# A change to a kernel

A Trainium2 kernel in raw Bass. Each change is traced through the code before it is run; then its result is given, and at the end why.

## The inputs

From the reference program:

~~~python
kernel_name = 'mk_hybrid_d1_jaxref_r8_1a0f43'
~~~

The reference program's inputs, by name, type and shape:

~~~text
L0_attn_a_x: float32 [2, 1024, 256]
L0_attn_a_Wq: float32 [256, 256]
L0_attn_a_Wk: float32 [256, 256]
L0_attn_a_Wv: float32 [256, 256]
L0_attn_a_Wo: float32 [256, 256]
L0_attn_b_attn_norm_w: float32 [256]
L0_attn_b_Wq: float32 [256, 256]
L0_attn_b_Wk: float32 [256, 256]
L0_attn_b_Wv: float32 [256, 256]
L0_attn_b_conv_q: float32 [256, 4]
L0_attn_b_conv_k: float32 [256, 4]
L0_attn_b_conv_v: float32 [256, 4]
L0_attn_b_Wbeta: float32 [32, 256]
L0_attn_b_out_norm_w: float32 [256]
L0_attn_b_Wout: float32 [256, 256]
L0_attn_b_mlp_norm_w: float32 [256]
L0_attn_b_Wgate: float32 [704, 256]
L0_attn_b_Wup: float32 [704, 256]
L0_attn_b_Wdown: float32 [256, 704]
L0_ffn_w_up_q: int32 [1024, 256]
L0_ffn_w_up_scale: float32 [1024, 4]
L0_ffn_b_up: float32 [1024]
L0_ffn_w_up_lora_a: float32 [256, 16]
L0_ffn_w_up_lora_b: float32 [16, 1024]
L0_ffn_w_down_q: int32 [256, 1024]
L0_ffn_w_down_scale: float32 [256, 16]
L0_ffn_b_down: float32 [256]
L0_ffn_w_down_lora_a: float32 [1024, 16]
L0_ffn_w_down_lora_b: float32 [16, 256]
~~~

## The kernel

This version passes the check below. Parts that the changes do not touch are left out, as marked.

~~~python
import concourse.bass as bass
from concourse import mybir
from contextlib import ExitStack
F32 = mybir.dt.float32
BF16 = mybir.dt.bfloat16
I32 = mybir.dt.int32
ACT = mybir.ActivationFunctionType
ALU = mybir.AluOpType
AX = mybir.AxisListType
B, T, D = 2, 1024, 256
H, DK = 32, 8
W = 128
NB = T // W
BT = B * W
KT = D // 128
HH = D // 128
HPH = H // HH
FF = 1024
FT = FF // 128
RANK = 16
QBLK = 64
INTER = 704
IT = (INTER + 127) // 128
TAPS = 4
C = 4
NC_ = W // C
VH = 2
VR = DK // VH
PAIRS_K = [(i, j) for j in range(C - 1) for i in range(j + 1, C)]
KV = DK + VR
# ... lines 31 to 36 stand in the diff
BIG = 1e30
LOG_EXP_SET = "natural_log_exp_and_others"
SILU_SET = "silu_and_others"
LN_EPS, RMS_EPS, L2_MIN2 = 1e-5, 1e-6, 1e-24
HALF = FT // 2
SUB = 32
SPAN = W + SUB
VE = DK + 1
RING = 3
# ... lines 46 to 49 left out
NEXT_AT = {"rstd": 3, "turn": 6, "queries": 8, "keys": 9, "second": 11, "third": 13}
PAIRS_AT = 4
TURN_AT = 20
UPG = HPH // 2
NG = B * HH
def layer_program(nc, a):
    with ExitStack() as ctx:
        def sb(name, shape, dt=F32):
# ... lines 58 to 65 stand in the diff
        lane_o = nc.dram_tensor("lane_o", (B, HH, 128, W), F32, kind="Internal").ap()
        ident = sb("ident", [128, 128])
        ones = sb("ones", [128, 128])
        head_sum = sb("head_sum", [128, 128])
        to_lanes = sb("to_lanes", [128, B * HH, 128])
        identb = sb("identb", [128, 128], BF16)
        nidentb = sb("nidentb", [128, 128], BF16)
        edge_mask = sb("edge_mask", [128, 2 * SUB], BF16)
# ... lines 74 to 76 left out
        wqkv_a = sb("wqkv_a", [128, KT, 3 * D])
        wo_a = sb("wo_a", [128, KT, D])
        wqkv_b = sb("wqkv_b", [128, KT, 3 * D])
        wbeta = sb("wbeta", [128, KT, H * VH])
        wout_b = sb("wout_b", [128, KT, D])
        wgu = sb("wgu", [128, KT, 2 * INTER])
        wdown_b = sb("wdown_b", [128, IT, D])
        norm_w = sb("norm_w", [128, 3, KT])
        conv_w = sb("conv_w", [128, 3, HH, TAPS])
        w_up = sb("w_up", [128, KT, FF])
        w_dn = sb("w_dn", [128, FT, D])
        b_up = sb("b_up", [128, FT])
        b_dn = sb("b_dn", [128, D])
        x_in = sb("x_in", [128, B, D])
        tok = sb("tok", [128, B, D])
        feat = sb("feat", [128, KT, B, W])
        tok_c = sb("tok_c", [128, B, D])
        feat_c = sb("feat_c", [128, KT, B, W])
# ... lines 95 to 106 left out
        rs_o = sb("rs_o", [128, BT])
        x1 = x_in
        x2_ring = sb("x2", [128, 3, B, D])
        z_ring = sb("z", [128, 2, B, D])
        hid = sb("hid", [128, FT, BT])
        hid_c = sb("hid_c", [128, HALF, BT])
        sqk = sb("sqk", [128, 2, HH * BT])
        conv = sb("conv", [128, 3, HH * BT])
        pieces = conv[:].bitcast(BF16).rearrange("p s (a t) -> p (s a) t", a=2).rearrange("p (s j) t -> p s j t", s=2)
        x_next = tok[:]
        tok_next = sqk[:, 0].rearrange("p (b d) -> p b d", b=B)
        q_stack = sb("q_stack", [128, RING, HPH, W], BF16)
        k_stack = sb("k_stack", [128, RING, HPH, 2 * W], BF16)
        v_ext = sb("v_ext", [128, B, 2, H, VE])
        mx = sb("mx", [128, NG, HPH])
        nmx = sb("nmx", [128, HPH])
        mpieces = sb("mpieces", [128, NG, 3, HPH], BF16)
        m_rows = sb("m_rows", [3 * HPH, 2, W], BF16)
# ... lines 125 to 127 left out
        sq = probs[:, 1, 0:D]
        o_rows = tok_c[:].rearrange("p b d -> p (b d)")
        rden = sb("rden", [128, HPH])
        raw = sb("raw", [128, 3, HH, B, TAPS - 1 + W])
        prodk = hid[:].rearrange("p a b -> p (a b)").rearrange("p (h b q c) -> p h b q c", h=HH, b=B, q=NPK + NPQ)
        beta_l = sb("beta_l", [128, W])
        k_l = sb("k_l", [128, DK, W])
        q_l = sb("q_l", [128, DK, W])
# ... lines 136 to 140 left out
        lane_buf = sb("lane_buf", [128, NC_ * VR * C * (DK + 1)])
        first = lane_buf[:].rearrange("p (c v i k) -> p c v i k", v=VR, i=C, k=DK + 1)
        u_l = sb("u_l", [128, NC_, VR, C])
        pair_l = u_l[:].rearrange("p c v i -> p (c v i)").rearrange("p (a c) -> p a c", c=NC_)
        state = sb("state", [128, NC_ + 1, VR, DK, C + 1])
        out_terms = lane_buf[:, 0:VR * W // 2 * (DK + C)].rearrange("p (v c i e) -> p v c i e", v=VR, i=C, e=DK + C)
        o_l = k_l[:].rearrange("p k t -> p (k t)")[:, 0:VR * W].rearrange("p (v c i) -> p v c i", v=VR, i=C)
        o_t = q_l[:, 0:DK // 2].rearrange("p k t -> p (k t)").rearrange("p (h b t) -> p h b t", h=HH, b=B)
        o_n = q_l[:, DK // 2:DK].rearrange("p k t -> p (k t)").rearrange("p (h b t) -> p h b t", h=HH, b=B)
        gate = probs[:, 0].rearrange("p (i t) -> p i t", i=2)
        bank = [ctx.enter_context(nc.psum_tensor(f"bank{i}", [128, 512], F32)) for i in range(8)]
        score_bank = (bank[3], bank[4])
        late_bank = (bank[4], bank[7])
        max_bank = bank[7][:, :].bitcast(BF16)
        early_in = sem("early_in")
        consts_in = sem("consts_in")
        weights_in = sem("weights_in")
        quant_in = sem("quant_in")
        dequantised = sem("dequantised")
        lora_in = sem("lora_in")
        lora_prod = sem("lora_prod")
        lora_added = sem("lora_added")
        consts_cast = sem("consts_cast")
        weights_scaled = sem("weights_scaled")
        zeroed = sem("zeroed")
        pad_out = sem("pad_out")
# ... lines 167 to 190 left out
        pieces_out = sem("pieces_out")
        stacks_in = [sem(f"stacks_in{r}") for r in range(RING)]
# ... lines 193 to 252 left out
        act_ready = sem("act_ready")
        mlp_done = sem("mlp_done")
        x3b_ready = sem("x3b_ready")
        hid_c_done = sem("hid_c_done")
        hid_c_ready = sem("hid_c_ready")
        ffn_c_half = sem("ffn_c_half")
        ffn_c_done = sem("ffn_c_done")
        out_ready = sem("out_ready")
# ... lines 261 to 267 stand in the diff
            (wo_a[:], a["wo_a"].rearrange("(k p) n -> p k n", p=128)),
            (b_up[:], a["b_up"]),
            (b_dn[:], a["b_dn"].broadcast_to([128, D])),
            (conv_w[:], a["conv_w"]),
            (wqkv_b[:], a["wqkv_b"].rearrange("(k p) n -> p k n", p=128)),
            (wbeta[:], a["wbeta"][:, 0, 0:H * VH].rearrange("(k p) n -> p k n", p=128)),
            (norm_w[:], a["norm_w"]),
            (wout_b[:], a["wout_b"].rearrange("(k p) n -> p k n", p=128)),
            (wgu[:], a["wgu"].rearrange("(k p) n -> p k n", p=128)),
        ]
        early = [(ident[:], a["ident"]), (eps[:], a["eps"])]
        consts = [(ones[:], a["ones"]), (head_sum[:], a["head_sum"]),
                  (to_lanes[:], a["to_lanes"]), (edge_mask_f, a["edge_mask"]),
                  (tri_mask_f, a["tri_mask"]), (stack_cols[:], a["stack_cols"])]
        staged = state[:].rearrange("p c v k j -> p (c v k j)").bitcast(I32)
        q_up = staged[:, 0:KT * FF]
        q_dn = staged[:, KT * FF:KT * FF + FT * D]
        s_up = lane_buf[:, 0:KT * FF]
        s_dn = lane_buf[:, KT * FF:KT * FF + FT * D]
        small = u_l[:].rearrange("p c v i -> p (c v i)")
        lora_a_up = small[0:RANK, 0:D]
        lora_b_dn = small[0:RANK, D:2 * D]
        lora_b_up = hid_c[0:RANK].rearrange("p a b -> p (a b)")
        lora_a_dn = hid[0:RANK, 4:8, :].rearrange("p a b -> p (a b)")
        block = ctx.enter_context(nc.Block())
        def terms_of(engine, cs, steps=range(C)):
            qc = q_l[:].rearrange("p k (c i) -> p i c k", i=C)
            n_c = cs.stop - cs.start
            for i in steps:
                for v in range(VR):
                    engine.tensor_tensor(out_terms[:, v, :, i, 0:DK], state[:, cs, v, :, C], qc[:, i, cs, :], ALU.mult)
                last = engine.tensor_tensor(
                    out_terms[:, :, :, i, DK:DK + C],
                    mm_[:, i, :, cs].rearrange("p j (o c) -> p o c j", o=1).broadcast_to([128, VR, n_c, C]),
# ... lines 302 to 307 left out
        def inner_tile(m, i):
            if i < HALF:
                return hid_c[0:m, i]
            return conv[0:m, 2, (i - HALF) * BT:(i - HALF + 1) * BT]
# ... lines 312 to 316 left out
        def _(sp):
            def load_x(n):
                if n >= 2:
                    sp.wait_ge(turned, n * 3 - 3)
                sp.dma_start(x_next, x_v[n:n + 1].rearrange("n p b d -> (n p) b d")).then_inc(x_loaded, 16)
            def load_residual(n):
                sp.wait_ge(x_used, n + 1)
                sp.dma_start(x_in[:], x_v[n:n + 1].rearrange("n p b d -> (n p) b d")).then_inc(x_again, 16)
            def load_stacks(n, g):
# ... lines 326 to 337 stand in the diff
                             .broadcast_to([1, HPH, 2 * W])).then_inc(pad_in[r], 16)
            def next_stacks(n, g):
                sp.wait_ge(scores2, (n * NG + g - RING + 1) * UPG)
                load_stacks(n, g)
                if n == 1 and g < RING:
                    load_pad(1, slot(n, g))
# ... lines 344 to 356 stand in the diff
                             o_l.rearrange("p v c i -> p (v c i)")).then_inc(o_out, 16)
            def outputs_in(n):
                sp.wait_ge(o_out, n * 16 + 16)
                for hh in range(HH):
                    sp.dma_start(o_t[:, hh], lane_o[:, hh].rearrange("b p t -> p b t")).then_inc(o_in, 16)
            def to_lanes_dma(n, after_c):
                def out(s, dst):
                    for hh in range(HH):
                        sp.dma_start(dst[:, hh].rearrange("b p t -> p b t"),
                                     conv[:, s, hh * BT:(hh + 1) * BT].rearrange("p (b t) -> p b t", b=B)
                                     ).then_inc(lanes_out, 16)
                sp.wait_ge(silu_ready, n * 3 + 3)
                out(2, lane_v)
                sp.wait_ge(unit_ready, n * 2 + 1)
                out(0, lane_q)
                sp.wait_ge(unit_ready, n * 2 + 2)
                out(1, lane_k)
                sp.wait_ge(lanes_out, n * 96 + 96)
                if after_c:
                    sp.wait_ge(wout_done, n)
                def into(src, dst):
                    sp.dma_start(dst[:].rearrange("p k t -> p (k t)"),
                                 src.rearrange("b hh (h o d) t -> (b hh h) o (d t)", o=1, d=DK)
                                 .broadcast_to([B * H, VH, DK * W])).then_inc(lanes_in, 16)
                into(lane_k, k_l)
                sp.dma_start(v_l.rearrange("p k t -> p (k t)"),
                             lane_v.rearrange("b hh (h v) t -> (b hh h) (v t)", v=VR)).then_inc(lanes_in, 16)
                into(lane_q, q_l)
            def body(t, scan=True, tail=True, following=True, front=True):
# ... lines 386 to 388 left out
                if front:
                    pieces_to_dram(n + 1)
                    sp.wait_ge(pieces_out, n * 144 + 288)
# ... lines 392 to 399 left out
                if n + 2 < NB:
# ... lines 401 to 403 left out
                if tail:
                    sp.wait_ge(out_ready, t)
                    sp.dma_start(out_v[t - 1:t].rearrange("n p b d -> (n p) b d"), x2(t - 1)
                                 ).then_inc(out_stored, 16)
            for dst, src in early:
                sp.dma_start(dst, src).then_inc(early_in, 16)
            load_x(0)
            for dst, src in consts:
# ... lines 412 to 420 stand in the diff
                sp.dma_start(wdown_b[0:m, i, :], a["wdown_b"][128 * i:128 * i + m, :]).then_inc(weights_in, 16)
# ... lines 422 to 428 stand in the diff
                load_pad(0, g)
            sp.wait_ge(tok_next_ready, 1)
            load_x(1)
            body(-1, scan=False, tail=False)
            body(0, tail=False)
            for t in range(1, NB - 2):
                body(t)
            body(NB - 2, front=False)
            body(NB - 1, following=False, front=False)
            body(NB, scan=False, following=False, front=False)
            sp.wait_ge(out_stored, 16 * NB)
        @block.gpsimd
        def _(pool):
            pool.memset(q_stack[:], 0.0).then_inc(zeroed, 1)
            pool.memset(v_ext[:], 0.0).then_inc(gstep, 1)
            pool.wait_ge(gstep, 1)
            pool.memset(v_ext[:, :, :, :, DK:DK + 1], 1.0).then_inc(zeroed, 1)
# ... lines 446 to 456 left out
            def first_terms(n):
                pool.wait_ge(scanned, n + 1)
                terms_of(pool, slice(0, NC_ // 2)).then_inc(terms_ready, 1)
# ... lines 460 to 473 left out
            def pair_rows(n):
                pool.wait_ge(pairs_copied, n + 1)
                at = NPK
                for i in range(C):
                    last = pool.tensor_copy(mm_[:, i, 0:i + 1, :], pair_l[:, at:at + i + 1, :])
                    at += i + 1
                last.then_inc(pairs_kept, 1)
            def values_til(n):
                pool.wait_ge(tm_ready, n + 1)
                pool.tensor_copy(first[:, :, :, :, DK], til[:, :, :, DK:KV].rearrange("p c i v -> p c v i")
# ... lines 484 to 497 left out
                pool.sem_clear(gstep)
            body(-1, scan=False, tail=False)
            body(0, tail=False)
            for t in range(1, NB - 1):
                body(t)
            body(NB - 1, following=False)
            body(NB, scan=False, following=False)
        @block.scalar
        def _(act):
            nc.scalar.preload_act_table_set(LOG_EXP_SET)
            act.dma_start(wqkv_a[:], a["wqkv_a"].rearrange("(k p) n -> p k n", p=128)).then_inc(early_in, 16)
            act.dma_start(q_up.rearrange("p (k n) -> p k n", k=KT),
                          a["q_up"].rearrange("(k p) n -> p k n", p=128)).then_inc(quant_in, 16)
            act.dma_start(q_dn.rearrange("p (k n) -> p k n", k=FT),
                          a["q_dn"].rearrange("(k p) n -> p k n", p=128)).then_inc(quant_in, 16)
            for half in range(128 // QBLK):
                rows = slice(half * QBLK, (half + 1) * QBLK)
                for scales, name, tiles in ((s_up, "s_up", KT), (s_dn, "s_dn", FT)):
                    src = a[name].rearrange("(k h) n -> h k n", h=128 // QBLK)[half:half + 1]
                    act.dma_start(scales[rows].rearrange("p (k n) -> p k n", k=tiles),
                                  src.broadcast_to([QBLK, tiles, src.shape[2]])).then_inc(quant_in, 16)
            for dst, src in [(lora_a_up, a["lora_a_up"]), (lora_b_dn, a["lora_b_dn"]),
                             (lora_b_up, a["lora_b_up"]), (lora_a_dn, a["lora_a_dn"])]:
                act.dma_start(dst, src).then_inc(lora_in, 16)
# ... lines 522 to 527 left out
            def rsqrt(dst, src, tmp, e, scale):
                done(act.activation(tmp, src, ACT.Ln, bias=eps[:, e:e + 1], scale=scale))
# ... lines 530 to 533 left out
            def turn_next(n):
                act.wait_ge(turned_next, n + 1)
                act.copy(feat_c[:].rearrange("p k b t -> p (k b t)"), bank[7][:]).then_inc(feat_next, 1)
# ... lines 537 to 539 left out
            def turn_a(n, k):
                act.wait_ge(turned, n * 3 + k)
                act.copy(feat[:].rearrange("p k b t -> p (k b t)"), bank[0][:]).then_inc(feat_ready, 1)
            def turn_c(n, k):
                act.wait_ge(turned_c, n * 2 + k)
                act.copy(feat_c[:].rearrange("p k b t -> p (k b t)"), bank[7][:]).then_inc(feat_c_ready, 1)
            def piece_first(n, s, after_p):
# ... lines 547 to 550 left out
                act.copy(pieces[:, s, 0], bank[6 + s][:]).then_inc(piece1, 1)
            def piece_second(n, s):
                act.wait_ge(rest1, n * 2 + s + 1)
                act.copy(pieces[:, s, 1], bank[6 + s][:]).then_inc(piece2, 1)
            def piece_third(n, s):
                act.wait_ge(rest2, n * 2 + s + 1)
                act.copy(pieces[:, s, 2], bank[6 + s][:]).then_inc(piece3, 1)
            def values_out(n):
                act.wait_ge(qkv_done, n * 3 + 3)
                for b in range(B):
                    last = act.copy(v_ext[:, b, 1, :, 0:DK],
                                    bank[6][:, b * D:(b + 1) * D].rearrange("p (h d) -> p h d", d=DK))
                last.then_inc(v_done, 1)
            def max_rows(n, g):
# ... lines 565 to 567 left out
                act.copy(m_rows[:, g % 2], max_bank[0:3 * HPH, 0:W]).then_inc(m_copied, 1)
                act.wait_ge(m_copied, n * NG + g + 1)
                for j in range(3):
                    act.dma_start(q_stack[MROW + j:MROW + j + 1, slot(n, g)], m_rows[j * HPH:(j + 1) * HPH, g % 2, :]
                                  ).then_inc(m_in[slot(n, g)], 16)
            def exp_of(n, u):
                act.wait_ge(scores2, n * N_UNITS + u + 1)
                act.activation(probs[:, u % 2], score_bank[u % 2][:], ACT.Exp,
                               scale=float(DK) ** -0.5).then_inc(exp_done, 1)
            def out_rows(n, g):
# ... lines 578 to 580 left out
                act.copy(o_rows, bank[5][:]).then_inc(o_copied, 1)
            def attention(n, after_p, front):
# ... lines 583 to 606 left out
                done(act.copy(v_ext[:, :, 0, :, 0:DK], v_ext[:, :, 1, :, 0:DK]))
# ... lines 608 to 612 left out
            def relu_a(n, i):
                act.wait_ge(hid_done, n * FT + i + 1)
                act.activation(hid[:, i, :], bank[1 + i % 2][:, 0:BT], ACT.Relu,
                               bias=b_up[:, i:i + 1]).then_inc(hid_ready, 1)
            def norms_z(n):
# ... lines 618 to 621 left out
                rsqrt(rstd[:], lnv[:], lnt[:], 1, 1.0 / D).then_inc(sq_rstd, 1)
# ... lines 623 to 629 left out
            def raw_of(n, s):
                act.wait_ge(projb_done, n * 4 + s + 2)
                for hh in range(HH):
                    last = act.copy(raw[:, s, hh, :, TAPS - 1:],
                                    bank[1 + s][:, hh * BT:(hh + 1) * BT].rearrange("p (b t) -> p b t", b=B))
# ... lines 635 to 648 left out
            def pairs_out(n):
                act.wait_ge(pairs_done, n + 1)
                act.copy(pair_l.rearrange("p a c -> p (a c)"), bank[6][:]).then_inc(pairs_copied, 1)
# ... lines 652 to 654 left out
            def output_rstd(n):
                act.wait_ge(oss_done, n + 1)
                rsqrt(rs_o[:], bank[6][:, 0:BT], rs_o[:], 1, 1.0 / D).then_inc(ors_ready, 1)
            def y_stats(n):
# ... lines 659 to 661 left out
                rsqrt(rstd_y[:], lnv_y[:], lnt_y[:], 1, 1.0 / D).then_inc(rstd_y_ready, 1)
            def y_scale(n):
                act.wait_ge(rstd_y_ready, n + 1)
                act.wait_ge(o_turned, min(n + 3, NB) * NG)
# ... lines 666 to 668 left out
            def gate_of(n, i):
# ... lines 670 to 673 left out
                act.activation(gate[0:m, i % 2], late_bank[i % 2][0:m, 0:BT], ACT.Silu).then_inc(gate_ready, 1)
# ... lines 675 to 677 left out
            def relu_c(n, i):
# ... lines 679 to 681 left out
                act.activation(hid_c[:, i % HALF, :], late_bank[i % 2][:, 0:BT], ACT.Relu,
                               bias=b_up[:, i:i + 1]).then_inc(hid_c_ready, 1)
            def body(t, scan=True, tail=True, following=True, front=True):
# ... lines 685 to 689 left out
                elif scan:
# ... lines 691 to 741 left out
                    nc.scalar.preload_act_table_set(LOG_EXP_SET)
                    l2_norms(n)
                if tail:
                    for i in range(HALF, FT):
                        relu_c(s, i)
                if scan:
                    if not following:
                        output_squares(t)
                        output_rstd(t)
                    y_stats(t)
                act.sem_clear(astep)
            act.wait_ge(early_in, 16 * (len(early) + 1))
            norm_next(0)
            turn_next(0)
            for s in range(2):
                piece_first(0, s, False)
            for s in range(2):
                piece_second(0, s)
            for s in range(2):
                piece_third(0, s)
            act.wait_ge(zeroed, 6)
            values_out(0)
            act.wait_ge(weights_in, 16 * (len(plain) + IT))
# ... lines 765 to 769 left out
            for t in range(1, NB - 2):
                body(t)
            body(NB - 2, front=False)
            body(NB - 1, following=False, front=False)
            body(NB, scan=False, following=False, front=False)
        MAX_AT = {}
        for step, (dn, *vs) in PASS1.items():
            for at, v in enumerate(vs):
                MAX_AT[4 * (step - BEGIN) + 1 + 2 * at] = (dn, v + (0 if dn else DONE_EARLY * UPG))
        PIECES_AT = {4 * (18 - BEGIN) + k: (0, 3, k) for k in range(4)}
        OUT_AT = {4 * (step - BEGIN) + 2: g for g, step in enumerate((11, 19, 27))}
        CUTS = N_UNITS + 1 - BEGIN, 28, 29, NC_
        @block.vector
        def _(dve):
# ... lines 784 to 795 left out
            def variance(src, st, m_v, ready):
                for b in range(B):
                    last = dve.bn_stats(st[:, b], src[:, b])
# ... lines 799 to 802 left out
            def subtract_scale(src, dst, m_v, rs, rs_sem, rs_count):
                dve.wait_ge(rs_sem, rs_count)
                for b in range(B):
                    last = dve.tensor_scalar(dst[:, b], src[:, b], m_v[:, b, 0:1], rs[:, b:b + 1],
                                             ALU.subtract, ALU.mult)
                return last
            def normalise(src, dst, st, m_v, rs, ready, rs_sem, rs_count):
                variance(src, st, m_v, ready)
                return subtract_scale(src, dst, m_v, rs, rs_sem, rs_count)
# ... lines 812 to 839 left out
            def out_scale(n, g):
# ... lines 841 to 845 left out
                done(dve.reciprocal(rden[:], ov[:, :, DK]))
                dve.tensor_tensor(
                    tok[:, b, hh * 128:(hh + 1) * 128].rearrange("p (h d) -> p h d", d=DK), ov[:, :, 0:DK],
                    rden[:].rearrange("p (h o) -> p h o", o=1).broadcast_to([128, HPH, DK]),
# ... lines 850 to 871 left out
            def convolve(n, s, front):
                dve.wait_ge(raw_ready, n * 3 + s + 1)
                if front and s == 0:
                    dve.wait_ge(pieces_out, n * 144 + 288)
                for tap in range(TAPS):
                    for hh in range(HH):
                        src = raw[:, s, hh, :, tap:tap + W]
                        dst = conv[:, s, hh * BT:(hh + 1) * BT].rearrange("p (b t) -> p b t", b=B)
                        w = conv_w[:, s, hh, tap:tap + 1]
                        if tap == 0:
                            last = dve.tensor_scalar(dst, src, w, None, ALU.mult)
                        else:
                            last = dve.scalar_tensor_tensor(out=dst, in0=src, scalar=w, in1=dst,
# ... lines 885 to 899 left out
            def products(n, hh):
                if hh == 0:
                    dve.wait_ge(unit_ready, n * 2 + 2)
                kk = conv[:, 1, hh * BT:(hh + 1) * BT].rearrange("p (b c i) -> p b i c", b=B, i=C)
                qq = conv[:, 0, hh * BT:(hh + 1) * BT].rearrange("p (b c i) -> p b i c", b=B, i=C)
                at = 0
                for j in range(C - 1):
                    m = C - 1 - j
                    last = dve.tensor_tensor(prodk[:, hh, :, at:at + m, :], kk[:, :, j + 1:C],
                                             kk[:, :, j:j + 1].broadcast_to([128, B, m, NC_]), ALU.mult)
                    at += m
                for i in range(C):
                    m = i + 1
                    last = dve.tensor_tensor(prodk[:, hh, :, at:at + m, :], kk[:, :, 0:m],
                                             qq[:, :, i:i + 1].broadcast_to([128, B, m, NC_]), ALU.mult)
                    at += m
                last.then_inc(prod_ready, 1)
            def til_first(n):
                dve.wait_ge(lanes_in, n * 48 + 48)
                dve.wait_ge(beta_ready, n + 1)
                for src, width, lo in ((k_l, DK, 0), (v_l, VR, DK)):
                    last = dve.scalar_tensor_tensor(
                        out=til[:, :, :, lo:lo + width].rearrange("p c i k -> p k (c i)"), in0=src[:], scalar=-1.0,
                        in1=beta_l[:].rearrange("p (o t) -> p o t", o=1).broadcast_to([128, width, W]),
                        op0=ALU.mult, op1=ALU.mult)
                mark(last)
            def pair_scale(n):
                dve.wait_ge(pairs_copied, n + 1)
                bc = beta_l[:].rearrange("p (c i) -> p i c", i=C)
                at = 0
                for j in range(C - 1):
                    m = C - 1 - j
                    last = dve.scalar_tensor_tensor(out=pair_l[:, at:at + m, :], in0=pair_l[:, at:at + m, :], scalar=-1.0,
                                                    in1=bc[:, j + 1:C], op0=ALU.mult, op1=ALU.mult)
                    at += m
                mark(last)
                done(dve.tensor_copy(state[:, 0, :, :, C], state[:, NC_, :, :, C]))
            def til_column(n, j):
                m = C - 1 - j
                at = PAIRS_K.index((j + 1, j))
                g = pair_l[:, at:at + m, :].rearrange("p i (c o) -> p c i o", o=1).broadcast_to([128, NC_, m, KV])
                done(dve.tensor_tensor(tmp_til[:, :, 0:m], g, til[:, :, j:j + 1].broadcast_to([128, NC_, m, KV]), ALU.mult))
# ... lines 942 to 948 left out
            def between(n, at, before, front):
                if at in PIECES_AT:
                    dn, g, step = PIECES_AT[at]
                    before = max_piece(n + dn, g, step, before)
                if at in MAX_AT:
                    dn, u = MAX_AT[at]
                    if front or not dn:
                        max_unit(n + dn, u)
                if at in OUT_AT:
                    out_scale(n, OUT_AT[at])
                return before
            def scan(n, lo, hi, following, front):
# ... lines 961 to 965 left out
                for c in range(lo, hi):
                    at = mark(dve.tensor_tensor(
                        first[:, c, :, :, 0:DK],
                        state[:, c, :, :, C].rearrange("p v (o k) -> p v o k", o=1).broadcast_to([128, VR, C, DK]),
                        til[:, c:c + 1, :, 0:DK].broadcast_to([128, VR, C, DK]), ALU.mult))
                    if following:
                        other = between(n + 1, 4 * c, other, front)
                    dve.wait_ge(vstep, at)
                    at = mark(dve.tensor_reduce(u_l[:, c], first[:, c], AX.X, ALU.add))
                    if following:
                        other = between(n + 1, 4 * c + 1, other, front)
                    dve.wait_ge(vstep, at)
                    at = mark(dve.tensor_tensor(
                        state[:, c, :, :, 0:C],
                        u_l[:, c].rearrange("p v (o i) -> p v o i", o=1).broadcast_to([128, VR, DK, C]),
                        kc[:, c:c + 1].broadcast_to([128, VR, DK, C]), ALU.mult))
                    if following:
                        other = between(n + 1, 4 * c + 2, other, front)
                    dve.wait_ge(vstep, at)
                    at = mark(dve.tensor_reduce(state[:, c + 1, :, :, C], state[:, c], AX.X, ALU.add))
                    if following:
                        other = between(n + 1, 4 * c + 3, other, front)
                    dve.wait_ge(vstep, at)
                    if (c + 1) * (DK + 1) >= NC_ // 2 * (DK + C) > c * (DK + 1):
                        dve.nop().then_inc(scanned, 1)
                return other
            def reduce_terms(half):
                cs = slice(half * NC_ // 2, (half + 1) * NC_ // 2)
# ... lines 994 to 998 left out
            def second_terms(i, before):
                if i == 0:
                    dve.wait_ge(vstep, before)
                return mark(terms_of(dve, slice(NC_ // 2, NC_), range(i, i + 1)))
# ... lines 1003 to 1016 left out
            def act_of(n, i):
                m = inner[i][1]
                dve.wait_ge(gate_ready, n * IT + i + 1)
                if i == HALF and n + 3 < NB:
                    dve.wait_ge(pieces_out, n * 144 + 576)
                dve.tensor_tensor(inner_tile(m, i), late_bank[i % 2][0:m, BT:2 * BT], gate[0:m, i % 2],
# ... lines 1023 to 1034 left out
            def body(t, has_scan=True, tail=True, following=True, front=True):
# ... lines 1036 to 1050 left out
                else:
                    other = None
                    for at in range(4 * CUTS[0] if following else 0):
                        other = between(n, at, other, front)
# ... lines 1055 to 1116 left out
                    if not following:
                        output_norm(t)
                    y_of(t)
                if following:
                    units(n)
                    products(n, 0)
                    products(n, 1)
                if tail:
                    result(s)
                dve.sem_clear(vstep)
            dve.nop().then_inc(x_used, 1)
            dve.wait_ge(early_in, 16 * (len(early) + 1))
            norm_next_vars(0)
            dve.tensor_scalar(nidentb[:], ident[:], -1.0, None, ALU.mult).then_inc(nident_ready, 1)
# ... lines 1131 to 1137 stand in the diff
            dve.wait_ge(consts_in, 16 * len(consts))
            dve.tensor_copy(identb[:], ident[:])
            dve.tensor_copy(edge_mask[:], edge_mask_f)
            dve.tensor_copy(tri_mask[:], tri_mask_f).then_inc(consts_cast, 1)
            dve.wait_ge(quant_in, 16 * (2 + 2 * (128 // QBLK)))
            dve.scalar_tensor_tensor(out=w_up[:].rearrange("p k n -> p (k n)"), in0=q_up, scalar=-7.5,
                                     in1=s_up, op0=ALU.add, op1=ALU.mult)
            dve.scalar_tensor_tensor(out=w_dn[:].rearrange("p k n -> p (k n)"), in0=q_dn, scalar=-7.5,
# ... lines 1146 to 1148 left out
            for k in range(KT):
# ... lines 1150 to 1156 left out
            for k in range(KT):
# ... lines 1158 to 1167 left out
            for t in range(1, NB - 2):
                body(t)
            body(NB - 2, front=False)
            body(NB - 1, following=False, front=False)
            body(NB, has_scan=False, following=False, front=False)
        @block.tensor
        def _(pe):
            f = feat[:].rearrange("p k b t -> p k (b t)")
            fc = feat_c[:].rearrange("p k b t -> p k (b t)")
            def turn(src, dst_bank):
                for k in range(KT):
                    for b in range(B):
                        at = (k * B + b) * W
                        last = pe.transpose(dst_bank[:, at:at + W], src[:, b, k * 128:(k + 1) * 128], ident[:])
# ... lines 1182 to 1192 left out
            def to_tokens(dst, src, w, tiles):
                for b in range(B):
                    for k, m in tiles:
                        last = pe.matmul(dst[:, b * D:(b + 1) * D], src[0:m, k, b * W:(b + 1) * W],
                                         w[0:m, k, :], start=(k == 0), stop=(k == tiles[-1][0]))
                return last
            def to_tokens_c(w, tile, tiles, final):
                for b in range(B):
                    for k, m in tiles:
                        last = pe.matmul(bank[5][:, b * D:(b + 1) * D], tile(m, k)[:, b * W:(b + 1) * W],
                                         w[0:m, k, :], start=(b == 0 and k == 0), stop=(k == final),
                                         skip_group_check=True)
                return last
            def queries_keys(n, s):
                if s == 0:
                    pe.wait_ge(feat_next, n + 1)
                    if n >= 2:
                        pe.wait_ge(pairs_copied, n - 1)
# ... lines 1211 to 1217 stand in the diff
            def leave_out(n, s, j, piece, rest):
                pe.wait_ge(piece, n * 2 + s + 1)
                pe.matmul(bank[6 + s][:], nidentb[:], pieces[:, s, j], start=False, stop=True,
                          skip_group_check=True).then_inc(rest, 1)
            def values_in(n, b):
                for k in range(KT):
                    last = pe.matmul(bank[6][:, b * D:(b + 1) * D], feat_c[:, k, b, :],
                                     wqkv_a[:, k, 2 * D:3 * D], start=(k == 0), stop=(k == KT - 1))
                if b == B - 1:
                    last.then_inc(qkv_done, 1)
            def scores_max(n, u):
                g, v = divmod(u, UPG)
                r = slot(n, g)
                if v == 0:
                    pe.wait_ge(stacks_in[r], turns(n, g) * 16 * STACK_DMAS)
                    if n == 0 and g < RING:
                        pe.wait_ge(pad_in[r], 16)
                    elif n == 1 and g < RING:
# ... lines 1236 to 1242 left out
                for e in range(2):
                    pe.matmul(edges[:, :, e * W:e * W + SUB], identb[:],
                              edge_mask[:, e * SUB:(e + 1) * SUB].rearrange("p (o s) -> p o s", o=1)
                              .broadcast_to([128, 2, SUB]), start=(e == 0), stop=False, skip_group_check=True)
                for hp in range(2):
                    for s in range(W // SUB):
                        last = pe.matmul(pb[s * SUB:(s + 1) * SUB, hp * SPAN:(hp + 1) * SPAN],
                                         q_stack[:, r, 2 * v + hp, s * SUB:(s + 1) * SUB],
                                         k_stack[:, r, 2 * v + hp, s * SUB:s * SUB + SPAN],
                                         start=False, stop=True, skip_group_check=True)
                last.then_inc(scores1, 1)
            def turn_max(n, g):
# ... lines 1255 to 1257 left out
                if g == DONE_EARLY and n + 1 < NB:
                    pe.wait_ge(piece3, n * 2 + 4)
                pe.transpose(max_bank[0:3 * HPH, 0:W], mpieces[:, g].rearrange("p j h -> p (j h)"),
                             identb[:]).then_inc(m_turned, 1)
            def scores(n, u):
# ... lines 1263 to 1271 left out
                pe.matmul(pb[:], identb[:], tri_mask[:].rearrange("p (o t) -> p o t", o=1)
                          .broadcast_to([128, 2, 2 * W]), start=True, stop=False, skip_group_check=True)
                for hp in range(2):
                    for kb in range(2):
                        at = (hp * 2 + kb) * W
                        last = pe.matmul(pb[:, at:at + W], k_stack[:, r, 2 * v + hp, kb * W:(kb + 1) * W],
                                         q_stack[:, r, 2 * v + hp, :], start=False, stop=True,
                                         skip_group_check=True)
                last.then_inc(scores2, 1)
            def values(n, u):
# ... lines 1282 to 1285 left out
                for hp in range(2):
                    b, h = divmod(2 * u + hp, H)
                    row, col = 32 * (h % 4), (h % HPH) // 4 * W
                    for kb in range(2):
                        last = pe.matmul(bank[5][row:row + VE, col:col + W], v_ext[:, b, kb, h, :],
# ... lines 1291 to 1301 left out
            def attention(n, after_p, front):
                pe.wait_ge(v_done, n + 1)
                for u in range(N_UNITS + 1):
# ... lines 1305 to 1310 left out
                    if u == PAIRS_AT and after_p:
                        pairs(n - 1)
# ... lines 1313 to 1349 left out
                to_tokens(bank[1], f, wo_a, [(k, 128) for k in range(KT)]).then_inc(wo_done, 1)
# ... lines 1351 to 1353 left out
            def ffn_up(n, i):
                if i >= 2:
                    pe.wait_ge(hid_ready, n * FT + i - 1)
                for k in range(KT):
                    last = pe.matmul(bank[1 + i % 2][:, 0:BT], w_up[:, k, i * 128:(i + 1) * 128],
                                     f[:, k], start=(k == 0), stop=(k == KT - 1))
                last.then_inc(hid_done, 1)
            def ffn_down(n):
                pe.wait_ge(hid_ready, n * FT + FT)
                to_tokens(bank[3], hid, w_dn, [(k, 128) for k in range(FT)]).then_inc(ffn_done, 1)
            def beta_in(n, front):
                if front:
                    pe.wait_ge(max_done, (n + 1) * N_UNITS + DONE_EARLY * UPG)
                for b in range(B):
                    for k in range(KT):
                        last = pe.matmul(bank[4][b * H * VH:(b + 1) * H * VH, 0:W], wbeta[:, k, :], feat[:, k, b, :],
                                         start=(k == 0), stop=(k == KT - 1))
                last.then_inc(projb_done, 1)
            def delta_in(n, front):
                for s in range(3):
                    if s == 2 and front:
                        turn_max(n + 1, 2)
                    for hh in range(HH):
                        for k in range(KT):
                            last = pe.matmul(bank[1 + s][:, hh * BT:(hh + 1) * BT],
                                             wqkv_b[:, k, s * D + hh * 128:s * D + (hh + 1) * 128],
                                             f[:, k], start=(k == 0), stop=(k == KT - 1))
# ... lines 1381 to 1386 left out
            def pairs(n):
# ... lines 1388 to 1396 left out
            def output_sums(n, front):
# ... lines 1398 to 1400 left out
                for hh in range(HH):
                    last = pe.matmul(bank[6][:, 0:BT], ones[:], o_n[:, hh].rearrange("p b t -> p (b t)"),
                                     start=(hh == 0), stop=(hh == HH - 1))
                last.then_inc(oss_done, 1)
            def output_product(n):
                pe.wait_ge(on_ready, n + 1)
                pe.wait_ge(ors_ready, n + 1)
                to_tokens(bank[6], o_n.rearrange("p k b t -> p k (b t)"), wout_b,
                          [(k, 128) for k in range(KT)]).then_inc(wout_done, 1)
            def gate_up(n, i):
# ... lines 1411 to 1415 left out
                for g in range(2):
                    for k in range(KT):
                        last = pe.matmul(late_bank[i % 2][0:m, g * BT:(g + 1) * BT],
                                         wgu[:, k, g * INTER + 128 * i:g * INTER + 128 * i + m],
                                         fc[:, k], start=(k == 0), stop=(k == KT - 1))
# ... lines 1421 to 1424 left out
            def ffn_c_up(n, lo, hi, following):
                for i in range(lo, hi):
# ... lines 1427 to 1432 left out
                    for k in range(KT):
                        last = pe.matmul(late_bank[i % 2][:, 0:BT], w_up[:, k, i * 128:(i + 1) * 128],
                                         fc[:, k], start=(k == 0), stop=(k == KT - 1))
# ... lines 1436 to 1441 left out
            def body(t, scan=True, tail=True, following=True, front=True):
# ... lines 1443 to 1445 left out
                elif scan:
                    pairs(t)
                if tail:
                    pe.wait_ge(m_copied, min(n * NG + NG + 2 if front else n * NG + NG, NB * NG))
# ... lines 1450 to 1481 left out
                if tail:
                    ffn_c_up(s, HALF, HALF + 2, following)
                if following:
                    square_sums(n)
                if tail:
                    ffn_c_down(s, 0)
                    ffn_c_up(s, HALF + 2, FT, following)
                    ffn_c_down(s, 1)
                if scan and not following:
                    output_sums(t, front)
                    output_product(t)
            pe.wait_ge(early_in, 16 * (len(early) + 1))
            turn_next(0)
            queries_keys(0, 0)
            queries_keys(0, 1)
            pe.wait_ge(nident_ready, 1)
            for s in range(2):
                leave_out(0, s, 0, piece1, rest1)
            for s in range(2):
                leave_out(0, s, 1, piece2, rest2)
            pe.wait_ge(piece3, 2)
            values_in(0, 0)
            values_in(0, 1)
            pe.wait_ge(v_done, 1)
            pe.wait_ge(lora_in, 64)
            for k in range(KT):
# ... lines 1508 to 1510 left out
            for k in range(FT):
                last = pe.matmul(bank[4 + k // 2][:, (k % 2) * D:(k % 2 + 1) * D],
# ... lines 1513 to 1524 left out
            for t in range(1, NB - 2):
                body(t)
            body(NB - 2, front=False)
            body(NB - 1, following=False, front=False)
            body(NB, scan=False, following=False, front=False)
def kernel(**inputs):
# ... lines 1531 to 1537 left out
    rows = lambda v: v.reshape(-1, 128).T
    ar = {
        "x": g[A + "x"],
        "wqkv_a": np.concatenate([g[A + "Wq"].T, g[A + "Wk"].T, g[A + "Wv"].T], axis=1),
        "wo_a": g[A + "Wo"].T,
        "wqkv_b": np.concatenate([g[Bp + "Wq"].T, g[Bp + "Wk"].T, g[Bp + "Wv"].T], axis=1),
        "wout_b": g[Bp + "Wout"].T,
        "wgu": np.concatenate([g[Bp + "Wgate"].T, g[Bp + "Wup"].T], axis=1),
        "wdown_b": g[Bp + "Wdown"].T,
        "norm_w": np.stack([rows(g[Bp + n]) for n in ("attn_norm_w", "out_norm_w", "mlp_norm_w")], axis=1),
        "conv_w": np.stack([g[Bp + n].reshape(HH, 128, TAPS).transpose(1, 0, 2)
                            for n in ("conv_q", "conv_k", "conv_v")], axis=1),
        "q_up": g[Fp + "w_up_q"].T, "s_up": g[Fp + "w_up_scale"].T, "b_up": rows(g[Fp + "b_up"]),
        "lora_a_up": g[Fp + "w_up_lora_a"].T, "lora_b_up": g[Fp + "w_up_lora_b"],
        "q_dn": g[Fp + "w_down_q"].T, "s_dn": g[Fp + "w_down_scale"].T, "b_dn": g[Fp + "b_down"][None],
        "lora_a_dn": g[Fp + "w_down_lora_a"].T, "lora_b_dn": g[Fp + "w_down_lora_b"],
    }
    wb = np.zeros((D, B, B, H, VH), np.float32)
    for b in range(B):
        wb[:, b, b] = g[Bp + "Wbeta"].T[:, :, None]
    ar["wbeta"] = wb.reshape(D, B, B * H * VH)
# ... lines 1559 to 1561 left out
    ar["head_sum"] = (p[:, None] // DK == p[None] // DK).astype(np.float32)
    lanes = np.zeros((128, B * HH, B * HH, HPH, VH), np.float32)
    for s in range(B * HH):
        lanes[:, s, s] = (p[:, None] // DK == np.arange(HPH)[None])[:, :, None]
# ... lines 1566 to 1575 left out
    pad = np.zeros((1, W + T), ml_dtypes.bfloat16)
    pad[:, :W] = -BIG
    ar["pad_row"] = pad
    ar["zero_rows"] = np.zeros((3, HPH, W), ml_dtypes.bfloat16)
    nc = bacc.Bacc("TRN2", target_bir_lowering=False, num_devices=1)
    arrays, aps = {}, {}
    for name, v in ar.items():
        v = np.ascontiguousarray(v)
        arrays[f"in_{name}"] = v
        aps[name] = nc.dram_tensor(f"in_{name}", v.shape, mybir.dt.from_np(v.dtype), kind="ExternalInput").ap()
    aps["out"] = nc.dram_tensor("out_x", (B, T, D), F32, kind="ExternalOutput").ap()
# ... lines 1587 to 1589 left out
~~~

## The check

Each version is built for the chip and then run in the instruction-level simulator with its race detector on. The run must end, and the outputs must be finite and agree with the reference within bounds. A version can fail by a data race, a semaphore race, a deadlock, NaN or inf, wrong values, a read of memory that it has not written, or a refusal by the build. The simulator fills memory that was never written with NaN and refuses most reads of bytes that still belong to an earlier tile.

## Change 1, to the kernel above

~~~diff
--- before.py
+++ after.py
@@ -31,6 +31,8 @@
 PAIRS_Q = [(i, j) for i in range(C) for j in range(i + 1)]
 NPK, NPQ = len(PAIRS_K), len(PAIRS_Q)
 PIECE_PAIRS = [(0, 0), (0, 1), (1, 0), (1, 1), (0, 2), (2, 0)]
+Q_PIECES = [(0, 2 * DK, (0, 0)), (2 * DK, 2 * DK, (1, 1)), (4 * DK, 2 * DK, (0, 2))]
+K_PIECES = [(0, 2 * DK, (0, 1)), (2 * DK, 2 * DK, (0, 1)), (4 * DK, DK, (2,)), (5 * DK, DK, (0,))]
 SROWS = DK * len(PIECE_PAIRS)
 MROW = SROWS
 PADROW = SROWS + 3
@@ -58,8 +60,8 @@
             return ctx.enter_context(nc.sbuf_tensor(name, shape, dt))
         def sem(name):
             return ctx.enter_context(nc.semaphore(name))
-        q_pieces = nc.dram_tensor("q_pieces", (NB, 3, HH, 128, B, W), BF16, kind="Internal").ap()
-        k_pieces = nc.dram_tensor("k_pieces", (3, HH, 128, B, W + T), BF16, kind="Internal").ap()
+        q_pieces = nc.dram_tensor("q_pieces", (NB, 3, HH, B, 128, W), BF16, kind="Internal").ap()
+        k_pieces = nc.dram_tensor("k_pieces", (NB + 1, 3, HH, B, 128, 2, W), BF16, kind="Internal").ap()
         lane_q = nc.dram_tensor("lane_q", (B, HH, 128, W), F32, kind="Internal").ap()
         lane_k = nc.dram_tensor("lane_k", (B, HH, 128, W), F32, kind="Internal").ap()
         lane_v = nc.dram_tensor("lane_v", (B, HH, 128, W), F32, kind="Internal").ap()
@@ -261,7 +263,7 @@
         out_stored = sem("out_stored")
         inner = [(i, min(128, INTER - 128 * i)) for i in range(IT)]
         N_UNITS = B * H // 2
-        STACK_DMAS = 2 * len(PIECE_PAIRS) + 1
+        STACK_DMAS = len(Q_PIECES) + len(K_PIECES) + 1
         x_v = a["x"].rearrange("b (n p) d -> n p b d", p=W)
         out_v = a["out"].rearrange("b (n p) d -> n p b d", p=W)
         plain = [
@@ -326,12 +328,18 @@
                 b, hh = divmod(g, HH)
                 r = slot(n, g)
                 sp.dma_start(q_stack[MROW:MROW + 3, r], a["zero_rows"]).then_inc(stacks_in[r], 16)
-                for at, (i, j) in enumerate(PIECE_PAIRS):
-                    rows = slice(at * DK, (at + 1) * DK)
-                    sp.dma_start(q_stack[rows, r], q_pieces[n:n + 1, i, hh, :, b, :].rearrange(
-                        "n (h d) t -> d (n h) t", d=DK)).then_inc(stacks_in[r], 16)
-                    sp.dma_start(k_stack[rows, r], k_pieces[j, hh, :, b, n * W:n * W + 2 * W].rearrange(
-                        "(h d) t -> d h t", d=DK)).then_inc(stacks_in[r], 16)
+                qs = q_pieces[n, :, hh, b].rearrange("p (d h) t -> p d (h t)", d=DK)
+                ks = k_pieces[n, :, hh, b].rearrange("p (d h) k t -> p d (h k t)", d=DK)
+                for into, of, pairs in ((q_stack, qs, Q_PIECES), (k_stack, ks, K_PIECES)):
+                    for row, rows, ps in pairs:
+                        if len(ps) == 1:
+                            src = of[ps[0]]
+                        elif ps[0] == ps[1]:
+                            src = of[ps[0]:ps[0] + 1].broadcast_to([2, DK, of.shape[2]])
+                        else:
+                            src = of[ps[0]:ps[1] + 1:ps[1] - ps[0]]
+                        sp.dma_start(into[row:row + rows, r].rearrange("p h t -> p (h t)"), src
+                                     ).then_inc(stacks_in[r], 16)
             def load_pad(n, r):
                 sp.dma_start(k_stack[PADROW:PADROW + 1, r],
                              a["pad_row"][:, n * W:(n + 2) * W].rearrange("a (o t) -> a o t", o=1)
@@ -344,13 +352,11 @@
             def pieces_to_dram(n):
                 sp.wait_ge(piece3, n * 2 + 2)
                 for p in range(3):
-                    sp.dma_start(q_pieces[n:n + 1, p].rearrange("n h p b t -> p (n h) b t"),
-                                 pieces[:, 0, p, :].rearrange("p (h b t) -> p h b t", h=HH, b=B)
-                                 ).then_inc(pieces_out, 16)
-                    for hh in range(HH):
-                        sp.dma_start(k_pieces[p, hh, :, :, n * W + W:n * W + 2 * W],
-                                     pieces[:, 1, p, hh * BT:(hh + 1) * BT].rearrange("p (b t) -> p b t", b=B)
-                                     ).then_inc(pieces_out, 16)
+                    sp.dma_start(q_pieces[n, p].rearrange("h b p t -> p (h b) t"),
+                                 pieces[:, 0, p, :].rearrange("p (a t) -> p a t", t=W)).then_inc(pieces_out, 16)
+                    for late in range(2):
+                        sp.dma_start(k_pieces[n + late, p, :, :, :, 1 - late].rearrange("h b p t -> p (h b) t"),
+                                     pieces[:, 1, p, :].rearrange("p (a t) -> p a t", t=W)).then_inc(pieces_out, 16)
             def outputs_out(n):
                 sp.wait_ge(o_ready, n + 1)
                 sp.dma_start(lane_o.rearrange("b hh (h v) t -> (b hh h) (v t)", v=VR),
@@ -412,9 +418,8 @@
                 sp.dma_start(dst, src).then_inc(consts_in, 16)
             sp.wait_ge(zeroed, 1)
             for p in range(3):
-                for hh in range(HH):
-                    sp.dma_start(k_pieces[p, hh, :, :, 0:W],
-                                 q_stack[:, 0, 0:B, :]).then_inc(pad_out, 16)
+                sp.dma_start(k_pieces[0, p, :, :, :, 0].rearrange("h b p t -> p (h b) t"),
+                             q_stack[:, 0, 0:HH * B, :]).then_inc(pad_out, 16)
             for dst, src in plain:
                 sp.dma_start(dst, src).then_inc(weights_in, 16)
             for i, m in inner:
@@ -422,7 +427,7 @@
             load_residual(0)
             pieces_to_dram(0)
             sp.wait_ge(pieces_out, 144)
-            sp.wait_ge(pad_out, 16 * 3 * HH)
+            sp.wait_ge(pad_out, 48)
             sp.wait_ge(stack_init, 2)
             for g in range(RING):
                 load_stacks(0, g)
@@ -1131,7 +1136,7 @@
             norm_next_apply(0)
             dve.wait_ge(zeroed, 6)
             dve.wait_ge(consts_in, 16 * len(consts))
-            dve.wait_ge(pad_out, 16 * 3 * HH)
+            dve.wait_ge(pad_out, 48)
             dve.tensor_scalar(q_stack[:], q_stack[:], stack_cols[:, 0:1], None, ALU.add).then_inc(stack_init, 1)
             done(dve.memset(k_stack[:], 0.0))
             dve.tensor_scalar(k_stack[:], k_stack[:], stack_cols[:, 1:2], None, ALU.add).then_inc(stack_init, 1)
@@ -1211,7 +1216,8 @@
                 for hh in range(HH):
                     for k in range(KT):
                         last = pe.matmul(bank[6 + s][:, hh * BT:(hh + 1) * BT],
-                                         wqkv_a[:, k, s * D + hh * 128:s * D + (hh + 1) * 128],
+                                         wqkv_a[:, k, s * D + hh * 128:s * D + (hh + 1) * 128].rearrange(
+                                             "p (h d) -> p d h", d=DK),
                                          fc[:, k], start=(hh == 0 and k == 0), stop=(k == KT - 1),
                                          skip_group_check=True)
                 last.then_inc(qkv_done, 1)
~~~

### Trace

1. The hunks in order.
   - (a) Adds `Q_PIECES` and `K_PIECES`, tables of (row, rows, pieces).
   - (b) Reshapes DRAM `q_pieces` to (NB, 3, HH, B, 128, W) and `k_pieces` to (NB+1, 3, HH, B, 128, 2, W).
   - (c) `STACK_DMAS` becomes the sum of the table lengths plus 1.
   - (d) `load_stacks` fills `q_stack`/`k_stack` slot r with 7 DMAs instead of 12; semaphore `stacks_in[r]`.
   - (e) `pieces_to_dram` stores each key piece twice; semaphore `pieces_out`.
   - (f) The zero pad becomes one DMA per piece into `k_pieces[0, p, ..., 0]`; semaphore `pad_out`.
   - (g), (h) The two `pad_out` waits, on the sync and vector queues, become 48.
   - (i) `queries_keys` permutes the stationary columns of `wqkv_a`; banks 6 and 7.

2. Tables. `PIECE_PAIRS` gives query pieces 0,0,1,1,0,2 and key pieces 0,1,0,1,2,0 at rows 0, 8, 16, 24, 32, 40. `Q_PIECES` puts (0,0) at row 0, (1,1) at 16 and (0,2) at 32: the list 0,0,1,1,0,2. `K_PIECES` puts (0,1) at 0, (0,1) at 16, 2 at 32 and 0 at 40: the list 0,1,0,1,2,0. Both agree, and together they cover rows 0 to 47, just below `MROW` = 48.

3. Permutation. Does the stack still receive head h, component d at the right place? `wqkv_a[...]` covers 128 columns numbered h*8+d; `rearrange("p (h d) -> p d h", d=DK)` walks d outermost, so output partition d*16+h holds column h*8+d. For example, partition 17 (d=1, h=1) takes column 9. The read back `"p (d h) t -> p d (h t)"` with d=8 splits partition into d and h=16, giving row d and free order (h, t). That is `q_stack[row, r, h, t]`, the layout that `scores_max` and `scores` index by `2 * v + hp`. Queries and keys (s=0,1) both take it; `values_in` keeps its plain columns, and `v_ext` is separate. The printed consumers of these products are `pieces` and the `leave_out` subtraction, which uses an identity and keeps the partition order.

4. Is the strided stationary operand legal? Its dim 0 still steps one partition of `wqkv_a`; the later steps are 1 element ×8 and 8 elements ×16, inside the row of 1536. The Trainium skill's SBUF page describes an operand as dim 0 giving partitions and later dims being element steps along the partition, which this form satisfies. It is 128 columns, fp32, and the output is 128 partitions by 256 columns, half a bank. Start flags are untouched. Whether the builder wants a two-dimensional stationary view is not settled by a printed line; element counts agree.

5. Query store. `pieces[:, 0, p, :]` is 512 wide, ordered hh*256+b*128+t as `queries_keys` and `fc` lay it down. `"p (a t) -> p a t", t=W` gives a = hh*2+b. The destination `"h b p t -> p (h b) t"` has h stride B·128·W and b stride 128·W, so (h b) merges and has the same order. Shapes are [128,4,128] on both sides.

6. Key store. For block n, `late=0` writes `k_pieces[n, p, ..., 1]` and `late=1` writes `k_pieces[n+1, p, ..., 0]`. Block 0: entry 0 half 1, entry 1 half 0. Block 3: entry 3 half 1, entry 4 half 0. Block 7: entry 7 half 1, entry 8 half 0, in bounds because the first size is NB+1 = 9. Thus entry n holds (block n−1, block n), the previous-then-current window that the old slice `n * W:n * W + 2 * W` gave. Within one half the strides are p: 256, b: 128·256, h twice that, so (h b) merges.

7. Is every byte of entry 0 written before `load_stacks(0, g)`? Half 0 comes from the pad DMA: `q_stack[:, 0, 0:HH * B, :]`, four of 16 head positions, zeros, shape [128,4,128]. Three DMAs give 48, and both waits ask 48; the reader on sync waits `pieces_out` 144 and `pad_out` 48. The pad is issued after `zeroed`, and the vector engine's overwrite of `q_stack` waits `pad_out` 48, so the source is not changed under the DMA. Waits that ask for the full increment are safe by the skill's DMA page.

8. Later blocks. `pieces_out` grows by 3·(1+2)·16 = 144 per block, as before. In `body`, `pieces_to_dram(n + 1)` is followed by `pieces_out >= n * 144 + 288`, that is (n+2) blocks complete. Loading entry n+1 then needs blocks n and n+1, both counted. For entry 7 the total required is 8·144 = 1152, the maximum total. The reuse waits in `convolve` (`n * 144 + 288`) and `act_of` (`n * 144 + 576`) keep their meaning. Could storing block n+1 hit entry n while it is loaded? It writes entries n+1 and n+2 only. Each half of each entry has at most one writer, so no write-write pair exists.

9. Stack count. `load_stacks` increments once for the zero rows, three times for queries and four for keys: 8·16 = 128. `STACK_DMAS` = 3+4+1 = 8, and `scores_max` waits `turns(n, g) * 16 * STACK_DMAS`, so every load must finish. `max_rows` writes rows 48 to 50 under `m_in`, separate. The reuse guard `scores2 >= (n * NG + g - RING + 1) * UPG` in `next_stacks` is unchanged.

10. DMA shapes. Query destination: [16, 16, 128] merged to [16, 2048]. Source for (0,0): `of[0:1].broadcast_to([2, DK, 2048])`, twice the eight rows; a repeated source is allowed. For (0,2): `of[0:3:2]`, pieces 0 and 2, not past size 3. Keys: [16, 4096] from (2, 8, 4096), and the single pieces are [8, 4096] both sides. The two- versus three-dimensional mismatch is the form `into` uses in `to_lanes_dma`, where [128, 1024] receives (64, 2, 1024); element order there is also outer pair then inner, and here piece then d gives row offset piece·8+d, which matches step 2. The (h k t) merge is contiguous, 32·128 = 4096 per d. The destination partitions are reached through dim 0 alone, including start rows 32 and 40.

11. Neighbours. Sync still waits `piece3` before storing, so all three pieces are in `conv`. Removed waits: none; only the number 96 became 48 in both places printed. Remaining users of the two DRAM tensors, if any, stand in lines left out.

12. Weighing. No fault was found: layouts, counts and producers agree. The riskiest new access is the load of `k_pieces[n]`, whose halves come from two different blocks; `sp.wait_ge(pieces_out, n * 144 + 288)` together with `sp.wait_ge(pad_out, 48)` closes it. The residual doubt is builder acceptance of the three-dimensional stationary view and the stepped slice. The forecast is a pass.

Verdict before the run: it passes the check (chance of passing: 88 in 100).

### Result

The version was refused by the build.

~~~text
AssertionError: matmul: the stationary operand (lhsT) lowers to [[1536, 128], [1, 8], [8, 16]], which must be a [K, M] pattern with exactly one free dimension (got 3 dims including the partition dim); slice or rearrange lhsT so its free dims merge (the compiler back end: "RHS AP can only have one free dimension")
  line 1593, in kernel: layer_program(nc, aps)
  line 1178, in layer_program: @block.tensor
  line 1501, in _: queries_keys(0, 0)
  line 1218, in queries_keys: last = pe.matmul(bank[6 + s][:, hh * BT:(hh + 1) * BT],
~~~

## Trying a fix

The build refuses the first `pe.matmul` of `queries_keys(0, 0)`. Its stationary operand lowers to [[1536, 128], [1, 8], [8, 16]]: 128 partitions at a pitch of `KT * 3 * D` = 1536, then d in steps of 1 and h in steps of 8. These free dims cannot merge, because 16 steps of 8 lie inside one step of 1; only one free dimension is allowed. Hunk (i), `rearrange("p (h d) -> p d h", d=DK)`, brought this in. The new stack loads still need output partition d*16+h, so the weights must lie in that column order before the matmul. The host already lays out `wqkv_a`; permuting `Wq` and `Wk` there keeps the plain slice contiguous and needs no SBUF. `Wv` keeps its order for `values_in`. No other printed stationary operand has such a view.

~~~diff
--- before.py
+++ after.py
@@ -1217,6 +1217,5 @@
                     for k in range(KT):
                         last = pe.matmul(bank[6 + s][:, hh * BT:(hh + 1) * BT],
-                                         wqkv_a[:, k, s * D + hh * 128:s * D + (hh + 1) * 128].rearrange(
-                                             "p (h d) -> p d h", d=DK),
+                                         wqkv_a[:, k, s * D + hh * 128:s * D + (hh + 1) * 128],
                                          fc[:, k], start=(hh == 0 and k == 0), stop=(k == KT - 1),
                                          skip_group_check=True)
@@ -1543,7 +1542,8 @@
     A, Bp, Fp = "L0_attn_a_", "L0_attn_b_", "L0_ffn_"
     rows = lambda v: v.reshape(-1, 128).T
+    by_component = lambda w: w.reshape(HH, HPH, DK, D).transpose(0, 2, 1, 3).reshape(D, D).T
     ar = {
         "x": g[A + "x"],
-        "wqkv_a": np.concatenate([g[A + "Wq"].T, g[A + "Wk"].T, g[A + "Wv"].T], axis=1),
+        "wqkv_a": np.concatenate([by_component(g[A + "Wq"]), by_component(g[A + "Wk"]), g[A + "Wv"].T], axis=1),
         "wo_a": g[A + "Wo"].T,
         "wqkv_b": np.concatenate([g[Bp + "Wq"].T, g[Bp + "Wk"].T, g[Bp + "Wv"].T], axis=1),
~~~

The stationary slice is again 128 adjacent columns, one free dimension. Host column hh*128 + d*16 + h now holds weight row hh*128 + h*8 + d, so `pieces` and the loads see the order the change intended. No semaphore count or buffer size moves. The remaining risk is a fault that the refusal hid: the two- against three-dimensional DMA shapes, the stepped piece slice, or a left-out user of the query and key columns. These look sound, so a pass is likely. Chance of passing: 87 in 100.

The patched version passed the check.

The pass confirms that one free dimension satisfies the build and that host-ordered `Wq` and `Wk` columns suit the new loads; the patched version was not run on a chip. The patch cures the fault for the check and gives up no part of the change. The phrase "16 steps of 8 lie inside one step of 1" is false: 16 steps of 8 span 128, and a merge needs that to be the outer step. The load of `wqkv_a` could also permute; untested.

## Why change 1 failed

Two free dims merge only when the outer step equals the inner count times the inner step; here 128 would be needed and the outer step is 1. The limit of one free dimension on a stationary operand comes from the message. Before the change the operand was a plain slice of adjacent columns, already one free dim, so it kept within the limit.

On a chip. The build refuses this version, so no program exists and nothing reaches a chip.

The trace in hindsight. Step 4 met the exact line and passed it. It reasoned from the general SBUF rule that "later dims" are "element steps along the partition", then conceded that a two-dimensional stationary view "is not settled by a printed line" and closed on "element counts agree". That rule settles where the partitions come from; how many free dims a stationary operand may have is a separate question. Step 12 carried the same point as residual doubt, yet the forecast stayed at 88.

The printed code gave a hint: other stationary operands, such as `wqkv_b[:, k, s * D + hh * 128:...]`, `feat_c[:, k, b, :]` and `identb[:]`, have one free dim, and `mpieces[:, g].rearrange("p j h -> p (j h)")`, passed to a transpose, is flattened.

The layouts and counts of steps 2, 3 and 5 to 10 agree with the code. The patched version drops the `rearrange` of step 3 but keeps the order that step 3 worked out, now made on the host, and its pass bears out the DMA shapes of step 10.

When a change puts a `rearrange` or another view of several dims on the stationary operand of a plain matmul (no DoubleRow `perf_mode`), compute the resulting step and count pairs: if the free dims do not merge into one, the build refuses it, and the operand has to be sliced or rearranged so that they do, or the permutation made elsewhere, for example in the stored data.
